# Selective state-space mixer followed by a quantised feed-forward block with normalisation

A Trainium2 kernel in raw Bass, and a series of changes to it. Each change is traced through the code, then its result is given.

`mixer_phase` walks 16 chunks of 512 tokens that alternate between the two batches: `walk` peels the first and last chunk and runs two chunks per `Fori` trip. In each chunk the gpsimd engine forms `dbu` and the gates, the scalar engine the decays and table functions, the vector engine the scans, convolution and sums, and the tensor engine the projections and transposes. While chunk `c` is scanned over 32 steps, the projections of the next chunk `f` and the output of the previous chunk `p` are fitted into its slots. Semaphores counted per chunk order the chunk buffers, and `rooms` hands the two banks `G` from one product to the next once the earlier one has been read. `ffn_phase` then transposes, splits, multiplies and normalises the result chunk by chunk.

## The inputs

The reference program's inputs, by name, type and shape:

~~~text
L0_attn_hidden_states: float32 [2, 4096, 512]
L0_attn_in_proj_w: float32 [2048, 512]
L0_attn_conv_w: float32 [1024, 1, 4]
L0_attn_conv_b: float32 [1024]
L0_attn_x_proj_w: float32 [96, 1024]
L0_attn_dt_proj_w: float32 [1024, 64]
L0_attn_dt_proj_b: float32 [1024]
L0_attn_A_log: float32 [1024, 16]
L0_attn_D: float32 [1024]
L0_attn_out_proj_w: float32 [512, 1024]
L0_ffn_W1: float32 [2048, 512]
L0_ffn_b1: float32 [2048]
L0_ffn_W2: float32 [512, 2048]
L0_ffn_b2: float32 [512]
~~~

## The kernel

This version passes the check below. Parts that the changes do not touch are left out, as marked.

~~~python
from contextlib import ExitStack
import concourse.bass as bass
from concourse import mybir
F32 = mybir.dt.float32
F32R = mybir.dt.float32r
ALU = mybir.AluOpType
ACT = mybir.ActivationFunctionType
AX = mybir.AxisListType
P = 128
BATCH, SEQ, DM = 2, 4096, 512
DI, NS, KC, DTR = 1024, 16, 4, 64
DFF = 2048
TC = 512
CHUNKS = BATCH * SEQ // TC
CPB = SEQ // TC
NB = DI // P
KM = DM // P
TB = TC // P
HB = NB // 2
XD = DTR + 2 * NS
NJ = DFF // P
EPS_LN = 1e-5
EPS_Q = 1e-5
ONE_UP = 1.0 + 2.0 ** -23
STEPS = 2 * NS
class Chunk:
    def __init__(self, i, j, bases=None):
        self.i, self.j, self.par, self.bases = i, j, j % 2, bases
    def count(self, per_chunk, count):
        base = self.bases[per_chunk] if self.bases else self.i * (2 * per_chunk)
        return base + (self.j * per_chunk + count)
    def token(self):
        return self.i * TC + (self.par * SEQ + self.j // 2 * TC)
    def near(self, d):
        return Chunk(self.i, self.j + d, self.bases)
def wait(eng, sem, chunk, per_chunk, count):
    value = chunk.count(per_chunk, count)
    if not isinstance(value, int) or value > 0:
        eng.wait_ge(sem, value)
def walk(eng, body):
    body(Chunk(0, 0), True, False)
    with eng.Fori(0, CHUNKS // 2 - 1) as i:
        bases = {n: eng.snap(i * (2 * n)) for n in (1, 4, 8, 16, 32, 64, 128)}
        for j in (1, 2):
            body(Chunk(i, j, bases), False, False)
    body(Chunk(CHUNKS // 2 - 1, 1), False, True)
KINDS = {"x": NB, "z": NB, "xd": 1, "ct": 1, "dt": NB, "y": NB, "o": TB}
CONV_STEP = 16
SLOTS = {}
for _tb in range(TB):
    for _s in range(8):
        SLOTS[_s, _tb] = [("x", _s, (_tb,))]
    for _s in range(8, 16):
        SLOTS[_s, _tb] = [("o", (_s - 8) // 2, (_s % 2 * TB + _tb,))]
SLOTS[CONV_STEP, 1] = [("z", 0, tuple(range(KM))), ("z", 1, tuple(range(KM))), ("xd", 0, tuple(range(NB)))]
SLOTS[17, 0] = [("ct", 0, ())]
DT_AT = {17: (0,), 18: (1, 2), 19: (3, 4), 20: (5, 6), 21: (7,)}
for _s, _tiles in DT_AT.items():
    for _n, _i in enumerate(_tiles):
        SLOTS.setdefault((_s, _n), []).append(("dt", _i, ()))
Z_AT = {18: 2, 20: 3, 22: 4, 24: 5, 26: 6, 27: 7}
for _s, _i in Z_AT.items():
    if _s in DT_AT:
        SLOTS[_s, 2], SLOTS[_s, 3] = [("z", _i, (0, 1))], [("z", _i, (2, 3))]
    else:
        for _tb in range(TB):
            SLOTS[_s, _tb] = [("z", _i, (_tb,))]
LN_STEP = 23
Z_SILU_STEP = STEPS - 1
SP_STEP = {19 + 2 * q: q for q in range(4)}
CONV_DONE = [(i // 2) * 2 * KC + 2 * (KC - 1) + i % 2 + 1 for i in range(NB)]
RESIDUAL_STEP = {10 + 2 * tb: tb for tb in range(TB)}
def banks():
    order = [("y", i) for i in range(NB)]
    for s in range(STEPS):
        for tb in range(TB):
            for kind, i, _ in SLOTS.get((s, tb), []):
                if (kind, i) not in order:
                    order.append((kind, i))
    return {name: n % 2 for n, name in enumerate(order)}
BANK = banks()
def mixer_phase(nc, x_tm, x_cm, w_in, conv_w, conv_b, w_xp, w_dt, b_dt, a_log, d_skip, w_out, b_rows, x1):
    ctx = ExitStack()
    with ctx:
        def sb(name, shape, dt=F32):
            return ctx.enter_context(nc.sbuf_tensor(name, shape, dt))
        def sem(name):
            return ctx.enter_context(nc.semaphore(name))
        win = sb("win", [P, 2, KM, P])
        wout = sb("wout", [P, NB, DM])
        wxp = sb("wxp", [P, NB, XD])
        wdt = sb("wdt", [DTR, DI])
        ident = sb("ident", [P, P])
        cw = sb("cw", [P, NB, KC])
        cb = sb("cb", [P, NB])
        bdt = sb("bdt", [P, NB])
        dsk = sb("dsk", [P, NB])
# ... lines 98 to 110 left out
        dbu = sb("dbu", [P, 2, 2, TC])
        h = sb("h", [P, 2, HB, TC])
        carry = sb("carry", [P, 2, NS, NB])
        xdbl = sb("xdbl", [XD, TC])
        ct = sb("ct", [P, 2, TB, XD])
# ... lines 116 to 119 left out
        def quarter(q):
            return slice(2 * q, 2 * q + 2)
        def t2(q):
            return xpad[:, 2 * (q % 2):2 * (q % 2) + 2, KC - 1:]
        def t3(q):
            return xpad[:, HB + 2 * (q % 2):HB + 2 * (q % 2) + 2, KC - 1:]
        G = [ctx.enter_context(nc.psum_tensor(f"gemm{i}", [P, 512], F32)) for i in range(2)]
        DA = [ctx.enter_context(nc.psum_tensor(f"decay{i}", [P, TC], F32)) for i in range(4)]
        HT = [ctx.enter_context(nc.psum_tensor(f"ht{i}", [P, 512], F32)) for i in range(2)]
# ... lines 129 to 135 left out
        x1_out = sem("x1_out")
        consts_set = sem("consts_set")
        ident_zero = sem("ident_zero")
        ident_set = sem("ident_set")
# ... lines 140 to 161 left out
        dbu_ready = sem("dbu_ready")
        scanned = sem("scanned")
        carried = sem("carried")
        ht_full = sem("ht_full")
        y_added = sem("y_added")
        gated = sem("gated")
        stats_ready = sem("stats_ready")
        stats_seen = sem("stats_seen")
# ... lines 170 to 173 left out
        N_WEIGHTS = 7
        SCANS = NS * NB
        DBUS = NS * HB
        ADDS = STEPS * TB
        def wait_full(eng, kind, chunk, i):
            wait(eng, full[kind], chunk, KINDS[kind], i + 1)
        def wait_read(eng, kind, chunk, i):
            wait(eng, read[kind], chunk, KINDS[kind], i + 1)
        block = ctx.enter_context(nc.Block())
        @block.sync
        def _(sp):
            def load_xt(token, kind):
                sp.dma_start(xt[:, :, :], x_cm.rearrange("(k p) t -> p k t", p=P)[:, :, bass.ds(token, TC)])\
                    .then_inc(xt_in[kind], 16)
            def load_win(kind, i):
                block_of = i + (NB if kind == "z" else 0)
                sp.dma_start(win[:, i % 2, :, :], w_in[block_of]).then_inc(win_in[kind][i % 2], 16)
            def load_bb(c, n):
                wait(sp, dbu_ready, c, DBUS, (n - 1) * HB)
                sp.dma_start(bb[:, n % 2, :], b_rows[c.par, n:n + 1, :].to_broadcast([P, TC])).then_inc(bb_in[n % 2], 16)
            def store_b(f):
                wait_read(sp, "xd", f, 0)
                sp.dma_start(b_rows[f.par, :, :], xdbl[DTR:DTR + NS, :]).then_inc(b_out, 16)
            def store_x1(p, token):
                wait(sp, x1_ready, p, 1, 1)
                sp.dma_start(x1[bass.ds(token, TC), :].rearrange("(a p) e -> p a e", p=P), xres[:, :, :])\
                    .then_inc(x1_out, 16)
            def load_x(p, token):
                wait(sp, x1_out, p, 16, 0)
                sp.dma_start(xres[:, :, :], x_tm[bass.ds(token, TC), :].rearrange("(a p) e -> p a e", p=P))\
                    .then_inc(x_in, 16)
# ... lines 205 to 219 left out
            def chunk(c, is_first, is_last):
                p, f = c.near(-1), c.near(1)
                fixed = isinstance(c.i, int)
                tok_c, tok_f, tok_p = (t if fixed else sp.snap(t) for t in (c.token(), f.token(), p.token()))
                if not is_last:
                    if is_first:
                        wait_full(sp, "x", c, NB - 1)
                    else:
                        wait_full(sp, "z", p, NB - 1)
                    load_xt(tok_f, "x")
                    load_win("x", 0)
                    load_win("x", 1)
                wait(sp, b_out, c, 16, 16)
                load_bb(c, 0)
                load_bb(c, 1)
                if not is_first:
                    load_x(p, tok_p)
                if not is_last:
                    for i in range(2, NB):
                        wait_full(sp, "x", f, i - 2)
                        load_win("x", i)
                        if i % 2 == 0:
                            load_bb(c, i // 2 + 1)
                    wait_full(sp, "x", f, NB - 1)
                else:
                    for n in range(2, 5):
                        load_bb(c, n)
                    wait_full(sp, "z", p, NB - 1)
                load_xt(tok_c, "z")
                load_win("z", 0)
                load_win("z", 1)
                for n in range(5, 10):
                    load_bb(c, n)
                for i in (2, 3):
                    wait_full(sp, "z", c, i - 2)
                    load_win("z", i)
                if not is_last:
                    store_b(f)
                for i, n in ((4, 10), (5, 11), (6, 12), (7, 13)):
                    load_bb(c, n)
                    wait_full(sp, "z", c, i - 2)
                    load_win("z", i)
                load_bb(c, 14)
                load_bb(c, 15)
                if not is_first:
                    store_x1(p, tok_p)
            walk(sp, chunk)
            last = Chunk(CHUNKS // 2 - 1, 1)
            load_x(last, last.token())
            store_x1(last, last.token())
            wait(sp, x1_out, last, 16, 16)
        @block.gpsimd
        def _(pool):
            nc.gpsimd.memset(minus1[:, :], -1.0).then_inc(consts_set, 1)
            nc.gpsimd.memset(epsln[:, :], EPS_LN).then_inc(consts_set, 1)
            nc.gpsimd.memset(ident[:, :], 0.0).then_inc(ident_zero, 1)
            pool.wait_ge(ident_zero, 1)
            nc.gpsimd.affine_select(out=ident[:, :], in_=ident[:, :], compare_op=ALU.not_equal, fill=1.0,
                                    base=0, pattern=[[-1, P]], channel_multiplier=1).then_inc(ident_set, 1)
            def gate(p, i):
                if i == 0:
                    wait(pool, z_ready, p, NB, NB)
                wait_read(pool, "y", p, i)
                nc.gpsimd.tensor_tensor(x[:, p.par, i, :], x[:, p.par, i, :], z[:, i, :], ALU.mult).then_inc(gated, 1)
            def chunk(c, is_first, is_last):
                for s in range(STEPS):
                    n, hf = s // 2, s % 2
                    if hf == 0:
                        wait(pool, bb_in[n % 2], c, NS // 2 * 16, (n // 2 + 1) * 16)
                    for q in (2 * hf, 2 * hf + 1):
                        m = n * HB + q
                        if n == 0:
                            wait(pool, dtx_ready, c, 4, q + 1)
                        wait(pool, scanned, c, SCANS, 2 * (m - 1))
                        nc.gpsimd.tensor_tensor(dbu[:, m % 2, :, :], dtx[:, quarter(q), :],
                                                bb[:, n % 2:n % 2 + 1, :].to_broadcast([P, 2, TC]),
                                                ALU.mult).then_inc(dbu_ready, 1)
                    if 1 <= s <= NB and not is_first:
                        gate(c.near(-1), s - 1)
            walk(pool, chunk)
            for i in range(NB):
                gate(Chunk(CHUNKS // 2 - 1, 1), i)
        @block.scalar
        def _(act):
            act.wait_ge(alog_in, 16)
            nc.scalar.activation(aneg[:, :, :], aneg[:, :, :], ACT.Exp).then_inc(a_exp, 1)
            act.wait_ge(weights_in, 16 * N_WEIGHTS)
            act.wait_ge(consts_set, 2)
            act.wait_ge(a_set, 1)
            def decays(c, s):
                n, hf = s // 2, s % 2
                for j in range(HB):
                    k = s * HB + j
                    i = hf * HB + j
                    if n == 0 and j % 2 == 0:
                        wait(act, dt_ready, c, 4, i // 2 + 1)
                    wait(act, scanned, c, SCANS, k - 3)
                    nc.scalar.activation(DA[k % 4][:, :], dt[:, c.par, i, :], ACT.Exp, scale=aneg[:, i, n:n + 1])\
                        .then_inc(decay_ready, 1)
            def take_x(f, i):
                wait_full(act, "x", f, i)
                nc.scalar.activation(xpad[:, i, KC - 1:], G[BANK["x", i]][:, :], ACT.Copy).then_inc(read["x"], 1)
            def silu_x(f, blocks):
                for i in blocks:
                    wait(act, conv_step, f, NB * KC, CONV_DONE[i])
                    nc.scalar.activation(x[:, f.par, i, :], x[:, f.par, i, :], ACT.Silu).then_inc(x_ready, 1)
            def take_xd(f):
                wait_full(act, "xd", f, 0)
                nc.scalar.activation(xdbl[:, :], G[BANK["xd", 0]][0:XD, :], ACT.Copy).then_inc(read["xd"], 1)
            def take_ct(f):
                wait_full(act, "ct", f, 0)
                nc.scalar.activation(ct[:, f.par, :, :],
                                     G[BANK["ct", 0]][:, 0:TB * XD].rearrange("p (a e) -> p a e", e=XD),
                                     ACT.Copy).then_inc(read["ct"], 1)
            def take_dt(f, i):
                wait_full(act, "dt", f, i)
                nc.scalar.activation(dt[:, f.par, i, :], G[BANK["dt", i]][:, :], ACT.Identity, bias=bdt[:, i:i + 1])\
                    .then_inc(read["dt"], 1)
# ... lines 338 to 352 left out
            def softplus_abs(f, q):
                wait(act, s1_ready, f, 4, q + 1)
                nc.scalar.activation(t2(q), dt[:, f.par, quarter(q), :], ACT.Abs).then_inc(abs2_ready, 1)
            def softplus_exp(f, q):
                wait(act, s_ready, f, 4, q + 1)
                nc.scalar.activation(t3(q), t3(q), ACT.Exp).then_inc(log1p_ready, 1)
            def take_z(c, i):
                if i == 0:
                    wait(act, gated, c, NB, 0)
                wait_full(act, "z", c, i)
                nc.scalar.activation(z[:, i, :], G[BANK["z", i]][:, :], ACT.Copy).then_inc(read["z"], 1)
            def silu_z(c):
                wait_read(act, "z", c, NB - 1)
                for i in range(NB):
                    nc.scalar.activation(z[:, i, :], z[:, i, :], ACT.Silu).then_inc(z_ready, 1)
            def norm_scale(p):
                wait(act, mv_ready, p, 1, 1)
                nc.scalar.activation(lnv[:, :], mv[:, :, 1], ACT.Ln, bias=epsln[:, :]).then_inc(lnv_ready, 1)
                wait(act, lnv_ready, p, 1, 1)
                nc.scalar.activation(rstd[:, :], lnv[:, :], ACT.Exp, scale=-0.5).then_inc(rstd_ready, 1)
            first = Chunk(0, 0)
            for i in range(NB):
                take_x(first, i)
            silu_x(first, range(NB))
            take_xd(first)
            take_ct(first)
            for i in range(NB):
                take_dt(first, i)
            for q in range(5):
                if q < 4:
                    softplus_e(first, q)
                    softplus_ln(first, q)
                    softplus_abs(first, q)
                if q:
                    softplus_exp(first, q - 1)
            decays(first, 0)
            def chunk(c, is_first, is_last):
                p, f = c.near(-1), c.near(1)
                for s in range(STEPS):
                    if s + 1 < STEPS:
                        decays(c, s + 1)
                    elif not is_last:
                        decays(f, 0)
                    if s == CONV_STEP:
                        for i in range(HB):
                            if i < 2:
                                take_z(c, i)
                            if not is_last:
                                silu_x(f, (2 * i, 2 * i + 1))
                        if not is_last:
                            take_xd(f)
                    if not is_last:
                        if 1 <= s <= NB:
                            take_x(f, s - 1)
                        if s == CONV_STEP + 2:
                            take_ct(f)
                        for i in DT_AT.get(s - 1, ()):
                            take_dt(f, i)
                        if s - 3 in SP_STEP:
                            softplus_exp(f, SP_STEP[s - 3])
                        if s - 2 in SP_STEP:
                            softplus_abs(f, SP_STEP[s - 2])
                        if s in SP_STEP:
                            softplus_e(f, SP_STEP[s])
                        if s - 1 in SP_STEP:
                            softplus_ln(f, SP_STEP[s - 1])
                    if s - 1 in Z_AT:
                        take_z(c, Z_AT[s - 1])
                    if s == LN_STEP + 1 and not is_first:
                        norm_scale(p)
                    if s == Z_SILU_STEP:
                        silu_z(c)
            walk(act, chunk)
            norm_scale(Chunk(CHUNKS // 2 - 1, 1))
        @block.vector
        def _(dve):
            dve.wait_ge(a_exp, 1)
            nc.vector.tensor_scalar(aneg[:, :, :], aneg[:, :, :], -1.0, None, ALU.mult).then_inc(a_set, 1)
            nc.vector.memset(hist[:, :, :, :], 0.0).then_inc(state_zero, 1)
            nc.vector.memset(carry[:, :, :, :], 0.0).then_inc(state_zero, 1)
            dve.wait_ge(weights_in, 16 * N_WEIGHTS)
            dve.wait_ge(state_zero, 2)
            def conv(f):
                wait(dve, hist_saved, f, 1, -1)
                nc.vector.tensor_copy(xpad[:, :, 0:KC - 1], hist[:, f.par, :, :]).then_inc(hist_put, 1)
                wait_full(dve, "o", f.near(-2), TB - 1)
                wait(dve, hist_put, f, 1, 1)
                for i in range(0, NB, 2):
                    for k in range(KC - 1, -1, -1):
                        for e in (i, i + 1):
                            if k == KC - 1:
                                wait_read(dve, "x", f, e)
                                ins = nc.vector.tensor_scalar(x[:, f.par, e, :], xpad[:, e, k:k + TC], cw[:, e, k:k + 1],
                                                              cb[:, e:e + 1], ALU.mult, ALU.add)
                            else:
                                wait(dve, conv_step, f, NB * KC, i * KC + 2 * (KC - 2 - k) + (e - i) + 1)
                                ins = nc.vector.scalar_tensor_tensor(x[:, f.par, e, :], xpad[:, e, k:k + TC],
                                                                     cw[:, e, k:k + 1], x[:, f.par, e, :],
                                                                     ALU.mult, ALU.add)
                            ins.then_inc(conv_step, 1)
                nc.vector.tensor_copy(hist[:, f.par, :, :], xpad[:, :, TC:]).then_inc(hist_saved, 1)
            def softplus_u(f, q):
                wait(dve, e_ready, f, 4, q + 1)
                nc.vector.tensor_scalar(t2(q), t2(q), 1.0, ONE_UP, ALU.add, ALU.max).then_inc(u_ready, 1)
            def softplus_ratio(f, q):
                wait(dve, l23_ready, f, 4, q + 1)
                nc.vector.tensor_tensor(t3(q), t3(q), t2(q), ALU.subtract).then_inc(s1_ready, 1)
            def softplus_s(f, q):
                wait(dve, abs2_ready, f, 4, q + 1)
                nc.vector.tensor_tensor(t3(q), t3(q), t2(q), ALU.subtract).then_inc(s_ready, 1)
            def softplus_sum(f, q):
                wait(dve, log1p_ready, f, 4, q + 1)
                nc.vector.scalar_tensor_tensor(dt[:, f.par, quarter(q), :], dt[:, f.par, quarter(q), :], 0.0, t3(q),
                                               ALU.max, ALU.add).then_inc(dt_ready, 1)
            def make_dtx(f, q):
                wait(dve, dt_ready, f, 4, q + 1)
                if q == 0:
                    wait(dve, x_ready, f, NB, NB)
                nc.vector.tensor_tensor(dtx[:, quarter(q), :], dt[:, f.par, quarter(q), :], x[:, f.par, quarter(q), :],
                                        ALU.mult).then_inc(dtx_ready, 1)
            def scan(c, s, j):
                n, hf = s // 2, s % 2
                if j == 0:
                    wait(dve, ht_full, c, ADDS, (s - 1) * TB)
                    wait(dve, carried, c, STEPS, s - 1)
                k = s * HB + j
                i = hf * HB + j
                wait(dve, decay_ready, c, SCANS, k + 1)
                if j % 2 == 0:
                    wait(dve, dbu_ready, c, DBUS, k // 2 + 1)
                nc.vector.tensor_tensor_scan(h[:, hf, j, :], DA[k % 4][:, :], dbu[:, k // 2 % 2, j % 2, :],
                                             carry[:, c.par, n, i:i + 1], ALU.mult, ALU.add).then_inc(scanned, 1)
            def save_state(c, s):
                n, hf = s // 2, s % 2
                wait(dve, scanned, c, SCANS, (s + 1) * HB)
                nc.vector.tensor_copy(carry[:, c.par, n, hf * HB:(hf + 1) * HB], h[:, hf, :, TC - 1]).then_inc(carried, 1)
            def add_to_y(c, s, tb):
                n, hf = s // 2, s % 2
                q = s * TB + tb
                wait(dve, ht_full, c, ADDS, q + 1)
                dst = yt[:, tb, hf * 512:hf * 512 + 512]
                cc = ct[:, c.par, tb, DTR + NS + n:DTR + NS + n + 1]
                if n == 0:
                    ins = nc.vector.tensor_scalar(dst, HT[q % 2][:, :], cc, None, ALU.mult)
                else:
                    wait(dve, y_added, c, ADDS, q - 2 * TB + 1)
                    ins = nc.vector.scalar_tensor_tensor(dst, HT[q % 2][:, :], cc, dst, ALU.mult, ALU.add)
                ins.then_inc(y_added, 1)
            def skip(p, i):
                wait_full(dve, "y", p, i)
                nc.vector.scalar_tensor_tensor(x[:, p.par, i, :], x[:, p.par, i, :], dsk[:, i:i + 1],
                                               G[BANK["y", i]][:, :], ALU.mult, ALU.add).then_inc(read["y"], 1)
            def residual(p, tb):
                if tb == 0:
# ... lines 507 to 519 left out
            def norm_apply(p):
                wait(dve, rstd_ready, p, 1, 1)
                for tb in range(TB):
                    ins = nc.vector.tensor_scalar(xres[:, tb, :], xres[:, tb, :], mv[:, tb, 0:1], rstd[:, tb:tb + 1],
                                                  ALU.subtract, ALU.mult)
                ins.then_inc(x1_ready, 1)
            first = Chunk(0, 0)
# ... lines 527 to 535 left out
            def chunk(c, is_first, is_last):
                p, f = c.near(-1), c.near(1)
                for s in range(STEPS):
                    for j in range(HB):
                        scan(c, s, j)
                        if s:
                            add_to_y(c, s - 1, j)
                        elif not is_first:
                            add_to_y(p, STEPS - 1, j)
                    save_state(c, s)
                    if not is_first:
                        if s == 0:
                            for i in range(NB):
                                skip(p, i)
                        if s in RESIDUAL_STEP:
                            residual(p, RESIDUAL_STEP[s])
                        if s == LN_STEP:
                            norm_sums(p)
                        if s == LN_STEP + 2:
                            norm_apply(p)
                    if not is_last:
                        if s == CONV_STEP:
                            conv(f)
                        if s - 4 in SP_STEP:
                            softplus_sum(f, SP_STEP[s - 4])
                        if s - 3 in SP_STEP:
                            softplus_s(f, SP_STEP[s - 3])
                        if s - 1 in SP_STEP:
                            softplus_u(f, SP_STEP[s - 1])
                        if s - 2 in SP_STEP:
                            softplus_ratio(f, SP_STEP[s - 2])
                        if s >= STEPS - 2:
                            for q in range(2 * (s % 2), 2 * (s % 2) + 2):
                                make_dtx(f, q)
            walk(dve, chunk)
            last = Chunk(CHUNKS // 2 - 1, 1)
            for tb in range(TB):
                add_to_y(last, STEPS - 1, tb)
            for i in range(NB):
                skip(last, i)
            for tb in range(TB):
                residual(last, tb)
            norm_sums(last)
            norm_apply(last)
        @block.tensor
        def _(pe):
            pe.wait_ge(ident_set, 1)
            def in_proj(kind, chunk, i, parts, room):
                if 0 in parts:
                    room(kind, chunk, i)
                    if i == 0:
                        wait(pe, xt_in[kind], chunk, 16, 16)
                    wait(pe, win_in[kind][i % 2], chunk, NB // 2 * 16, (i // 2 + 1) * 16)
                for k in parts:
                    ins = nc.tensor.matmul(G[BANK[kind, i]][:, :], win[:, i % 2, k, :], xt[:, k, :],
                                           start=(k == 0), stop=(k == KM - 1))
                if KM - 1 in parts:
                    ins.then_inc(full[kind], 1)
            def x_proj(f, parts, room):
                if 0 in parts:
                    room("xd", f, 0)
                for i in parts:
                    wait(pe, x_ready, f, NB, i + 1)
                    ins = nc.tensor.matmul(G[BANK["xd", 0]][0:XD, :], wxp[:, i, :], x[:, f.par, i, :],
                                           start=(i == 0), stop=(i == NB - 1))
                if NB - 1 in parts:
                    ins.then_inc(full["xd"], 1)
            def transpose_xd(f, room):
                wait_read(pe, "xd", f, 0)
                room("ct", f, 0)
                for tb in range(TB):
                    ins = nc.tensor.transpose(G[BANK["ct", 0]][:, tb * XD:(tb + 1) * XD], xdbl[:, tb * P:(tb + 1) * P],
                                              ident[0:XD, 0:XD])
                ins.then_inc(full["ct"], 1)
            def dt_proj(f, i, room):
                room("dt", f, i)
                nc.tensor.matmul(G[BANK["dt", i]][:, :], wdt[:, i * P:(i + 1) * P], xdbl[0:DTR, :], start=True,
                                 stop=True).then_inc(full["dt"], 1)
            def transpose_y(p, i, room):
                if i == 0:
                    wait(pe, y_added, p, ADDS, ADDS)
                room("y", p, i)
                for tb in range(TB):
                    ins = nc.tensor.transpose(G[BANK["y", i]][:, tb * P:(tb + 1) * P], yt[:, tb, i * P:(i + 1) * P],
                                              ident[:, :])
                ins.then_inc(full["y"], 1)
            def out_proj(p, tb, parts, room):
                if 0 in parts:
                    room("o", p, tb)
                for i in parts:
                    if tb == 0:
                        wait(pe, gated, p, NB, i + 1)
                    ins = nc.tensor.matmul(G[BANK["o", tb]][:, :], x[:, p.par, i, tb * P:(tb + 1) * P], wout[:, i, :],
                                           start=(i == 0), stop=(i == NB - 1))
                if NB - 1 in parts:
                    ins.then_inc(full["o"], 1)
            def transpose_h(c, s, tb):
                q = s * TB + tb
                if tb == 0:
                    wait(pe, scanned, c, SCANS, (s + 1) * HB)
                wait(pe, y_added, c, ADDS, q - 1)
                for j in range(HB):
                    ins = nc.tensor.transpose(HT[q % 2][:, j * P:(j + 1) * P], h[:, s % 2, j, tb * P:(tb + 1) * P],
                                              ident[:, :])
                ins.then_inc(ht_full, 1)
            def rooms(held):
                def room(kind, chunk, i):
                    bank = BANK[kind, i]
                    if held[bank]:
                        wait_read(pe, held[bank][0], held[bank][1], held[bank][2])
                    held[bank] = (kind, chunk, i)
                return room
            def last_z(p):
                held = [None, None]
                for i in (NB - 2, NB - 1):
                    held[BANK["z", i]] = ("z", p, i)
                return held
            first = Chunk(0, 0)
            room = prologue = rooms([None, None])
            for i in range(NB):
                in_proj("x", first, i, range(KM), room)
            pe.wait_ge(weights_in, 16 * N_WEIGHTS)
            x_proj(first, range(NB), room)
            transpose_xd(first, room)
            for i in range(NB):
                dt_proj(first, i, room)
            def chunk(c, is_first, is_last):
                p, f = c.near(-1), c.near(1)
                room = prologue if is_first else rooms(last_z(p))
                def slot(s, tb):
                    for kind, i, parts in SLOTS.get((s, tb), ()):
                        if kind == "z":
                            in_proj("z", c, i, parts, room)
                        elif kind == "o":
                            if not is_first:
                                out_proj(p, i, parts, room)
                        elif not is_last:
                            if kind == "x":
                                in_proj("x", f, i, parts, room)
                            elif kind == "xd":
                                x_proj(f, parts, room)
                            elif kind == "ct":
                                transpose_xd(f, room)
                            else:
                                dt_proj(f, i, room)
                if not is_first:
                    for i in range(NB):
                        transpose_y(p, i, room)
                for s in range(STEPS):
                    for tb in range(TB):
                        transpose_h(c, s, tb)
                        slot(s, tb)
            walk(pe, chunk)
            last = Chunk(CHUNKS // 2 - 1, 1)
            room = rooms(last_z(last))
            for i in range(NB):
                transpose_y(last, i, room)
            for tb in range(TB):
                out_proj(last, tb, range(NB), room)
def ffn_phase(nc, x1, w1, b1, w2, b2, out):
    ctx = ExitStack()
    with ctx:
        def sb(name, shape, dt=F32):
            return ctx.enter_context(nc.sbuf_tensor(name, shape, dt))
        def sem(name):
            return ctx.enter_context(nc.semaphore(name))
# ... lines 702 to 705 left out
        ident = sb("ident2", [P, P])
        ones = sb("ones", [P, P])
        sums = sb("sums", [P, 2])
        thr = sb("thr", [P, 2, 2])
# ... lines 710 to 722 left out
        XT = [ctx.enter_context(nc.psum_tensor(f"xt_ps{i}", [P, TC], F32)) for i in range(2)]
        HP = [ctx.enter_context(nc.psum_tensor(f"hidden_ps{i}", [P, TC], F32)) for i in range(2)]
        OP = [ctx.enter_context(nc.psum_tensor(f"out_ps{i}", [P, DM], F32)) for i in range(TB)]
        raw_in = sem("raw_in")
        raw2_in = sem("raw2_in")
        bias_in = sem("bias_in")
        consts_set = sem("consts_set2")
        ident_zero = sem("ident_zero2")
        ident_set = sem("ident_set2")
# ... lines 732 to 755 left out
        PAIRS = CHUNKS // 2
        @block.sync
        def _(sp):
# ... lines 759 to 764 left out
            def load(first, par):
                sp.dma_start(xr[:, par, :, :], x1[bass.ds(first, TC), :].rearrange("(a p) e -> p a e", p=P))\
                    .then_inc(x_in[par], 16)
# ... lines 768 to 781 left out
            for par in range(2):
                sp.wait_ge(stored[par], PAIRS * 16)
        @block.gpsimd
        def _(pool):
            nc.gpsimd.memset(epsln[:, :], EPS_LN).then_inc(consts_set, 1)
            nc.gpsimd.memset(ones[:, :], 1.0).then_inc(consts_set, 1)
            nc.gpsimd.memset(ident[:, :], 0.0).then_inc(ident_zero, 1)
            pool.wait_ge(ident_zero, 1)
            nc.gpsimd.affine_select(out=ident[:, :], in_=ident[:, :], compare_op=ALU.not_equal, fill=1.0,
                                    base=0, pattern=[[-1, P]], channel_multiplier=1).then_inc(ident_set, 1)
            pool.sem_inc(added, TB)
        def chunk_order(eng, body):
            with eng.Fori(0, PAIRS - 1) as i:
# ... lines 795 to 799 left out
        def _(act):
            act.wait_ge(bias_in, 32)
            act.wait_ge(consts_set, 2)
            def split_hi(it):
                for k in range(KM):
                    act.wait_ge(xt_full, it * KM + k + 1)
                    nc.scalar.activation(xhi[:, k, :], XT[k % 2][:, :], ACT.Copy).then_inc(hi_ready, 1)
            split_hi(0)
            def chunk(i, it, par, last):
                for j in range(NJ):
                    act.wait_ge(hp_full, it * NJ + j + 1)
                    if j >= 2:
                        act.wait_ge(hlo_ready, it * NJ + j - 1)
                    nc.scalar.activation(hr[:, j % 2, :], HP[j % 2][:, :], ACT.Relu, bias=b1c[:, j:j + 1])\
                        .then_inc(relu_done, 1)
                if not last:
                    split_hi(it + 1)
                act.wait_ge(mv_ready, it + 1)
                nc.scalar.activation(lnv[:, :], mv[:, :, 1], ACT.Ln, bias=epsln[:, :]).then_inc(lnv_ready, 1)
                act.wait_ge(lnv_ready, it + 1)
                nc.scalar.activation(rstd[:, :], lnv[:, :], ACT.Exp, scale=-0.5).then_inc(rstd_ready, 1)
            chunk_order(act, chunk)
        @block.vector
        def _(dve):
# ... lines 824 to 832 left out
            dve.wait_ge(thr_step, 1)
            nc.vector.tensor_scalar(thr[:, :, 1], thr[:, :, 0], -1.0, None, ALU.mult).then_inc(thr_step, 1)
            dve.wait_ge(thr_step, 2)
            for w in range(2):
# ... lines 837 to 852 left out
            split_lo(0)
            def chunk(i, it, par, last):
                for j in range(NJ):
                    dve.wait_ge(relu_done, it * NJ + j + 1)
                    if j >= 2:
                        dve.wait_ge(h_used, it * NJ + j - 1)
                    nc.vector.tensor_copy(hhi[:, j % 2, :], hr[:, j % 2, :]).then_inc(hhi_ready, 1)
                    dve.wait_ge(hhi_ready, it * NJ + j + 1)
                    nc.vector.tensor_tensor(hlo[:, j % 2, :], hr[:, j % 2, :], hhi[:, j % 2, :].bitcast(F32),
                                            ALU.subtract).then_inc(hlo_ready, 1)
                    if j >= 8 and j < 8 + TB:
                        tb = j - 8
                        nc.vector.tensor_tensor(xr[:, par, tb, :], xr[:, par, tb, :], b2r[:, :], ALU.add)\
                            .then_inc(res_ready, 1)
                if not last:
                    split_lo(it + 1)
                dve.wait_ge(h_used, it * NJ + NJ)
                dve.wait_ge(res_ready, it * TB + TB)
                for tb in range(TB):
                    nc.vector.tensor_tensor(xr[:, par, tb, :], OP[tb][:, :], xr[:, par, tb, :], ALU.add).then_inc(added, 1)
                for tb in range(TB):
                    dve.wait_ge(added, it * TB + TB + tb + 1)
                    nc.vector.bn_stats(stats[:, tb, :], xr[:, par, tb, :]).then_inc(stats_ready, 1)
                dve.wait_ge(stats_ready, it * TB + TB)
                dve.sem_inc(stats_seen, 1)
                for tb in range(TB):
                    ins = nc.vector.bn_aggr(mv[:, tb, :], stats[:, tb, :])
                ins.then_inc(mv_ready, 1)
                dve.wait_ge(rstd_ready, it + 1)
                for tb in range(TB):
                    ins = nc.vector.tensor_scalar(xr[:, par, tb, :], xr[:, par, tb, :], mv[:, tb, 0:1],
                                                  rstd[:, tb:tb + 1], ALU.subtract, ALU.mult)
                ins.then_inc(y_ready, 1)
            chunk_order(dve, chunk)
        @block.tensor
        def _(pe):
            pe.wait_ge(consts_set, 2)
            pe.wait_ge(sums_ready, 2)
            nc.tensor.matmul(XT[0][:, 0:2], ones[:, :], sums[:, :], start=True, stop=True).then_inc(total_ready, 1)
            pe.wait_ge(ident_set, 1)
            pe.wait_ge(quantised, 2 * KM)
            def transposes(it, par, i, blocks):
                pe.wait_ge(x_in[par], i * 16 + 16)
                for k in blocks:
                    if k >= 2:
                        pe.wait_ge(lo_ready, it * KM + k - 1)
                    for tb in range(TB):
                        ins = nc.tensor.transpose(XT[k % 2][:, tb * P:(tb + 1) * P],
                                                  xr[:, par, tb, k * P:(k + 1) * P], ident[:, :])
                    ins.then_inc(xt_full, 1)
            transposes(0, 0, 0, range(KM))
            def chunk(i, it, par, last):
                def up(j):
                    if j >= 2:
                        pe.wait_ge(relu_done, it * NJ + j - 1)
                    for k in range(KM):
                        for part in (xhi, xlo):
                            ins = nc.tensor.matmul(HP[j % 2][:, :], w1q[:, k, j * P:(j + 1) * P], part[:, k, :],
                                                   start=(k == 0 and part is xhi), stop=(k == KM - 1 and part is xlo))
                    ins.then_inc(hp_full, 1)
                def down(j):
                    pe.wait_ge(hlo_ready, it * NJ + j + 1)
                    for tb in range(TB):
                        if j == 0:
                            pe.wait_ge(added, it * TB + tb + 1)
                        for part in (hhi, hlo):
                            ins = nc.tensor.matmul(OP[tb][:, :], part[:, j % 2, tb * P:(tb + 1) * P], w2q[:, j, :],
                                                   start=(j == 0 and part is hhi), stop=(j == NJ - 1 and part is hlo))
                    ins.then_inc(h_used, 1)
                pe.wait_ge(lo_ready, it * KM + KM)
                up(0)
                for j in range(NJ):
                    if j + 1 < NJ:
                        up(j + 1)
                    if j == NJ - 2 and not last:
                        transposes(it + 1, 1 - par, i + par, range(2))
                    down(j)
                    if j == NJ - 2 and not last:
                        transposes(it + 1, 1 - par, i + par, range(2, KM))
            chunk_order(pe, chunk)
def build(nc, x_tm, x_cm, w_in, conv_w, conv_b, w_xp, w_dt, b_dt, a_log, d_skip, w_out, w1, b1, w2, b2, out):
    nc.disable_value_cache = True
    b_rows = nc.dram_tensor("b_rows", [2, NS, TC], F32, kind="Internal").ap()
    x1 = nc.dram_tensor("x1", [BATCH * SEQ, DM], F32, kind="Internal").ap()
    mixer_phase(nc, x_tm, x_cm, w_in, conv_w, conv_b, w_xp, w_dt, b_dt, a_log, d_skip, w_out, b_rows, x1)
    ffn_phase(nc, x1, w1, b1, w2, b2, out)
def kernel(L0_attn_hidden_states, L0_attn_in_proj_w, L0_attn_conv_w, L0_attn_conv_b, L0_attn_x_proj_w,
# ... lines 940 to 964 left out
    args = [nc.dram_tensor(name, a.shape, F32, kind="ExternalInput").ap() for name, a in arrays.items()]
    out = nc.dram_tensor("out", [BATCH * SEQ, DM], F32, kind="ExternalOutput").ap()
# ... lines 967 to 970 left out
~~~

## The check

Each version is built for the chip and then run in the instruction-level simulator with its race detector on. The run must end, and the outputs must be finite and agree with the reference within bounds. A version can fail by a data race (a PSUM bank conflict among them), a semaphore race, a deadlock, NaN or inf, wrong values, a read of memory that it has not written, or a refusal by the build. The simulator fills memory that was never written with NaN and refuses most reads of bytes that still belong to an earlier tile.

## Change 1, to the kernel above

~~~diff
--- before.py
+++ after.py
@@ -623,8 +623,6 @@
                 if 0 in parts:
                     room("o", p, tb)
                 for i in parts:
-                    if tb == 0:
-                        wait(pe, gated, p, NB, i + 1)
                     ins = nc.tensor.matmul(G[BANK["o", tb]][:, :], x[:, p.par, i, tb * P:(tb + 1) * P], wout[:, i, :],
                                            start=(i == 0), stop=(i == NB - 1))
                 if NB - 1 in parts:
~~~

The change removes the tensor engine's per-block waits on `gated` in `out_proj`, so its matmuls for `tb == 0` start without them. Two things are to be checked: whether every `out_proj` read of `x[:, p.par, i, :]` inside `walk` is ordered after `gate`'s write of that block, and whether the same order holds for the `out_proj` calls that follow `walk`.

Inside `walk`, `out_proj` for `tb == 0` takes blocks 0 to 3 in the slots of step 8 and blocks 4 to 7 in those of step 9. Ahead of them `transpose_h` waits for `scanned` counts 36 and 40, and those scans wait on `dbu_ready` from the products of the same step. `gate(c.near(-1), s - 1)` follows the products of step `s`, so gates 0 to 6 precede step 8's products and gate 7 precedes step 9's. Each Q7 core takes its instructions in order, and an instruction completes only when all eight cores are done. The products' completion therefore covers the gates, and these reads stay ordered.

After `walk` the eight gates run with no product behind them. The tensor engine issues eight `transpose_y` and then `out_proj(last, tb, range(NB), room)`. Bank 0 is held by `("y", last, 6)`, so `room` waits for the seventh `read["y"]`, an increment of `skip` on the vector engine. Gate 0 itself waits for the first one, and its write raises only `gated`. The matmul of block 0 can read `x` while `gate` rewrites it: a data race.

Verdict: it fails with a data race.

Result: the version failed with a data race.

~~~text
RaceCondition: Single-core race (core 0)
READ(x) without proper synchronization with prior op WRITE(x) which is Pool instruction #1154, but this READ is only synchronized with Pool instructions through #1153.
Prior Instruction I-2074 :  PL TensorTensor wait:S[y_read]>=121 out=[dt.float32@x_set+4096:[[8192, 128], [1, 512]]] in=[dt.float32@x_set+4096:[[8192, 128], [1, 512]], dt.float32@z_set:[[4096, 128], [1, 512]]] op=AluOpType.mult  update:S[gated]++1
Current Instruction I-19393 :  PE Matmult wait:S[y_read]>=127 out=[dt.float32@gemm0_set:[[512, 128], [1, 512]]] in=[dt.float32@wout_set:[[4096, 128], [1, 512]], dt.float32@x_set+4096:[[8192, 128], [1, 128]]] start_tensor_calc=True stop_tensor_calc=False tile_size=(128, 128) tile_position=(0, 0) 
~~~

## Change 2, to the kernel above

~~~diff
--- before.py
+++ after.py
@@ -70,6 +70,7 @@
 SP_STEP = {19 + 2 * q: q for q in range(4)}
 CONV_DONE = [(i // 2) * 2 * KC + 2 * (KC - 1) + i % 2 + 1 for i in range(NB)]
 RESIDUAL_STEP = {10 + 2 * tb: tb for tb in range(TB)}
+EXP_LN = "natural_log_exp_and_others"
 def banks():
     order = [("y", i) for i in range(NB)]
     for s in range(STEPS):
@@ -306,6 +307,8 @@
             act.wait_ge(weights_in, 16 * N_WEIGHTS)
             act.wait_ge(consts_set, 2)
             act.wait_ge(a_set, 1)
+            def exp_ln_tables():
+                act.preload_act_table_set(EXP_LN)
             def decays(c, s):
                 n, hf = s // 2, s % 2
                 for j in range(HB):
@@ -374,6 +377,7 @@
             for i in range(NB):
                 take_x(first, i)
             silu_x(first, range(NB))
+            exp_ln_tables()
             take_xd(first)
             take_ct(first)
             for i in range(NB):
@@ -400,6 +404,7 @@
                             if not is_last:
                                 silu_x(f, (2 * i, 2 * i + 1))
                         if not is_last:
+                            exp_ln_tables()
                             take_xd(f)
                     if not is_last:
                         if 1 <= s <= NB:
@@ -422,6 +427,7 @@
                         norm_scale(p)
                     if s == Z_SILU_STEP:
                         silu_z(c)
+                        exp_ln_tables()
             walk(act, chunk)
             norm_scale(Chunk(CHUNKS // 2 - 1, 1))
         @block.vector
~~~

The change adds `exp_ln_tables`, which preloads the table set `natural_log_exp_and_others`, and calls it after the prologue's `silu_x`, before `take_xd` at `CONV_STEP`, and after `silu_z`. Two things are to be checked: whether every activation following a preload runs with a table set that holds its function, and whether the active set on entry to the `Fori` body is the same from the prologue and the back edge.

`exp_ln_tables` holds one call, `act.preload_act_table_set(EXP_LN)`, with no wait and no `.then_inc`, so every semaphore count stays as it was. From each preload up to the next `silu_x` or `silu_z`, the printed activations are `Copy`, `Identity`, `Abs`, `Exp` and `Ln`. The Trainium skill, page "ScalarE: Activation LUTs", puts exp and ln together in `natural_log_exp_and_others` and copy, identity and abs in every set. For `Silu`, and for anything else outside the active set, the same page states that a compiler pass puts a load before every activation that needs one. Each activation therefore finds its function.

The `Fori` body is first entered after `body(Chunk(0, 0), True, False)`, whose step 31 ends with `silu_z(c)` and `exp_ln_tables()`. The back edge follows the call with `j` equal to 2, whose step 31 ends with the same two lines. Both paths bring the same set to the `Exp` of `decays(c, 1)`. The last chunk omits the call at step 16 together with `silu_x`, and preloads once more after `silu_z`, ahead of the final `norm_scale`.

Verdict: it passes the check.

Result: the version passed the check.

## Change 3, to the kernel above

~~~diff
--- before.py
+++ after.py
@@ -620,6 +620,8 @@
                                               ident[:, :])
                 ins.then_inc(full["y"], 1)
             def out_proj(p, tb, parts, room):
+                if tb == 0 and 0 in parts:
+                    wait(pe, gated, p, NB, NB)
                 if 0 in parts:
                     room("o", p, tb)
                 for i in parts:
~~~

The change makes the tensor engine wait, before the first part of `out_proj` for `tb == 0`, until `gated` counts all `NB` blocks of `p`. Two things are to be checked: whether `gate` for block `NB - 1` can finish without anything the tensor engine issues after this wait, and whether `gated` reaches the awaited count both inside `walk` and in the calls after it.

`gate(p, 7)` stands in the gpsimd stream at step 8, directly after the products `m` = 16 and 17. The new wait is met in slot `(8, 0)`, after `transpose_h(c, 8, 0)` has passed its wait for 36 of `scanned`. Those 36 scans needed `dbu_ready` at 18, so products 16 and 17 are already done and gate 7 is next. It needs `read["y"]` for block 7, which comes from `skip(p, 7)` at vector step 0, ahead of the step 8 scans in the vector stream, and the one wait in `skip` is for the `transpose_y` issued before step 0. `z_ready` is asked for by gate 0 alone, which lies earlier in the same stream. Nothing behind the new wait is needed, so no circle forms.

`gated` rises once per `gate`, eight per chunk, and none run in the first chunk, where `out_proj` is skipped too. In chunk number `g` the awaited count is 8(g - 1) + 8 = 8g, exactly what the gates up to then deliver. After `walk` the count is 7 * 16 + 8 + 8 = 128, reached by the eight trailing gates. They wait on `silu_z` and `skip`, fed by `transpose_y` calls issued before `out_proj`. The wait is always met.

Verdict: it passes the check.

Result: the version passed the check.
